# Masked attention driving coupled FitzHugh-Nagumo oscillators integrated by Runge-Kutta steps

A Trainium2 kernel in raw Bass, and a series of changes to it. Each change is traced through the code, then its result is given.

The kernel first runs masked softmax attention for eight batches, adding each output column into `drive` in SBUF, then integrates a coupled oscillator for 512 steps of four stages each. In every stage TensorE multiplies the tanh of the state, split into two fp16 parts, by the coupling matrix, also split in two, with one PSUM bank per column chunk and stage parity. VectorE transposes each product, forms the next stage's state and the remaining tanh part, and does the slow variable's algebra between these; ScalarE computes tanh, the first tanh part and the square. The small state arrays are slices of `xb`, the buffer that held `x` during attention. Order between engines comes from explicit semaphores, and a vector instruction that reads an earlier vector result relies on a wait whose count was raised by, or leads back through another engine to, that write or a later vector instruction.

## The inputs

The reference program's inputs, by name, type and shape:

~~~text
x: float32 [8, 512, 1024]
cond_2048: float32 [8, 1024]
L0_cond_Wq: float32 [16, 512, 32]
L0_cond_Wk: float32 [16, 512, 32]
L0_cond_Wv: float32 [16, 512, 32]
L0_cond_Wo: float32 [512, 512]
L1_cond_coupling: float32 [1024, 1024]
L1_cond_bias: float32 [1024]
~~~

## The kernel

This version passes the check below.

~~~python
import concourse.bass as bass
from concourse import mybir
from contextlib import ExitStack
F32 = mybir.dt.float32
F16 = mybir.dt.float16
I32 = mybir.dt.int32
ALU = mybir.AluOpType
ACT = mybir.ActivationFunctionType
AX = mybir.AxisListType
P = 128
B = 8
T = 512
N = 1024
NC = N // P
KT = T // P
DK = 32
VROW = 2 * DK
COLS = NC * B
BANK = 512
NBANK = 8
HALVES = N // BANK
TILES = BANK // P
MASKED = -1e30
DT, EPS, ALPHA, BETA, CLAMP = 0.01, 0.08, 0.7, 0.8, 20.0
SHIFT = ALPHA / BETA
STAGES = 4
STEPS = T
RISE = DT / 2 * EPS
STEP = [DT / 2, DT / 2, DT, DT / 6]
THIRD = 5592405 / 2 ** 24
G1 = [1 - BETA * RISE, 1.0, 0.0]
G2 = [1 - BETA * RISE * G1[0], -BETA * RISE * G1[1], 1.0]
G3 = [1 - 2 * BETA * RISE * G2[0], -2 * BETA * RISE * G2[1], -2 * BETA * RISE * G2[2]]
P_SUM = [(k == 0) + 2 * G1[k] + 2 * G2[k] + G3[k] for k in range(3)]
Q_SUM = [-DT * RISE * G2[0], 1 - DT * RISE * G2[1], 2 - DT * RISE * G2[2]]
CHUNKS = [(0, 2), (2, 5), (5, 8)]
NCH = len(CHUNKS)
ORDER = [(0, 0), (0, 1), (0, 2), (1, 0), (1, 1), (2, 0), (1, 2), (2, 1), (2, 2)]
PARTS = 2
FIRST, REST = range(PARTS)
SQ = 32
STRIPS = P // SQ
ROWS = PARTS * B
PE_STAGES = 2
UNROLLED = 2
TANH_SCALE = 4096.0
COUP_EXP = 14
DRIVE_LOADS = 8
MATRICES = 4
FILLED = MATRICES + 8
STORE_STEPS = 32
def build(nc, x, x_pt, cond, cond_p, wq, wk, wv, wo, coupling_t, bias_p, out_pt):
    ctx = ExitStack()
    with ctx:
        def sb(name, shape, dt=F32):
            return ctx.enter_context(nc.sbuf_tensor(name, shape, dt))
        def sem(name):
            return ctx.enter_context(nc.semaphore(name))
        drive = sb("drive", [P, T + 2, COLS])
        steps = drive[:, 1:1 + T, :]
        drive_cols = drive[:, :, :].rearrange("p t c -> p (t c)")
        coup = sb("coup", [P, NC, PARTS, STRIPS, NC, SQ], F16)
        tanh_parts = sb("tanh_parts", [P, 2, NC, ROWS], F16)
        turned_sums = sb("turned_sums", [P, NC, SQ])
        xb = sb("xb", [P, KT, N])
        w_qkv = sb("w_qkv", [P, KT, 3 * DK])
        q_aug = sb("q_aug", [P, N])
        k_aug = sb("k_aug", [P, N])
        head_t = sb("head_t", [P, BANK])
        wo_sum = sb("wo_sum", [P, T])
        mask_v = sb("mask_v", [P, N])
        mask_bc = mask_v[0:DK + 1, :]
        v_t = mask_v[VROW:VROW + DK, :]
        v_sb = sb("v_sb", [P, NC, DK])
        probs = sb("probs", [P, 2, N])
        probs_t = sb("probs_t", [P, NC, BANK])
        neg_max = sb("neg_max", [P, NC])
        row_sum = sb("row_sum", [P, NC])
        inv_sum = sb("inv_sum", [P, NC])
        row_scale = sb("row_scale", [P, NC])
        ident = sb("ident", [P, P])
        stack = sb("stack", [P, P // DK, DK])
        stack_sum = sb("stack_sum", [P, DK])
        ones_row = sb("ones_row", [1, P])
        col_max = sb("col_max", [P, NC])
        all_max = sb("all_max", [P, 1])
        top = sb("top", [1, 1])
        power = sb("power", [P, 1])
        inv_power = sb("inv_power", [P, 1])
        coup_scale = sb("coup_scale", [P, 1])
        cond_sb = sb("cond_sb", [P, NC, B])
        bias_sb = sb("bias_sb", [P, NC])
        step_scale = sb("step_scale", [P, STAGES])
        states = iter(range(0, KT * N, COLS))
        def state():
            first = next(states)
            return xb[:, :, :].rearrange("p c n -> p (c n)")[:, first:first + COLS]
        q_st = [state() for s in range(STAGES)]
        q_raw = state()
        tanh_sb = state()
        square = state()
        square0 = state()
        cubic = state()
        base = state()
        z = state()
        z2 = state()
        z3 = state()
        z_first_part = state()
        forecast = state()
        drive_step = state()
        less_q = state()
        tanh_hat = state()
        p_st = state()
        p_raw = state()
        bias_b = state()
        drive_b = state()
        drive_p = state()
        g0 = state()
        y = state()
        y_less = state()
        q_share = state()
        rise = [state() for k in (1, 2)]
        q_sum = [state() for k in range(3)]
        p_sum = [state() for k in range(4)]
        z_rest = state()
        ps = ctx.enter_context(nc.psum_tensor("ps", [P, NBANK, BANK], F32))
        score_ps = [ps[:, 0:2, :].rearrange("p a n -> p (a n)"), ps[:, 2:4, :].rearrange("p a n -> p (a n)")]
        turn_ps = [ps[:, 4, :], ps[:, 5, :]]
        head_ps = ps[:, 6, :]
        out_ps = [ps[:, 7, :], ps[:, 6, :]]
        qkv_ps = score_ps[0]
        small_ps = ps[:, 7, :]
        coup_loaded = [sem(f"coup_loaded{c}") for c in range(NC)]
        consts_loaded = sem("consts_loaded")
        wo_loaded = sem("wo_loaded")
        drive_loaded = sem("drive_loaded")
        x_loaded = sem("x_loaded")
        mask_loaded = sem("mask_loaded")
        stored = sem("stored")
        pool_ready = sem("pool_ready")
        stack_ready = sem("stack_ready")
        wo_summed = sem("wo_summed")
        wo_ready = sem("wo_ready")
        maxes_ready = sem("maxes_ready")
        max_turned = sem("max_turned")
        top_ready = sem("top_ready")
        max_spread = sem("max_spread")
        scale_ready = sem("scale_ready")
        coup_high = sem("coup_high")
        coup_low = sem("coup_low")
        setup = sem("setup")
        qkv_done = sem("qkv_done")
        q_ready = sem("q_ready")
        k_ready = sem("k_ready")
        v_copied = sem("v_copied")
        mask_row_ready = sem("mask_row_ready")
        v_turned = sem("v_turned")
        v_ready = sem("v_ready")
        scores_done = sem("scores_done")
        max_ready = sem("max_ready")
        probs_ready = sem("probs_ready")
        turned = [sem("turned0"), sem("turned1")]
        turned_copied = [sem("turned_copied0"), sem("turned_copied1")]
        head_done = sem("head_done")
        head_ready = sem("head_ready")
        inv_ready = sem("inv_ready")
        row_scale_ready = sem("row_scale_ready")
        out_done = sem("out_done")
        out_added = sem("out_added")
        product_done = [sem(f"product_done{j}") for j in range(NCH)]
        product_turned = [sem(f"product_turned{j}") for j in range(NCH)]
        q_next = [sem(f"q_next{j}") for j in range(NCH)]
        tanh_ready = [sem(f"tanh_ready{j}") for j in range(NCH)]
        first_ready = [sem(f"first_ready{j}") for j in range(NCH)]
        rest_ready = [sem(f"rest_ready{j}") for j in range(NCH)]
        start_ready = sem("start_ready")
        start_done = sem("start_done")
        start_turned = sem("start_turned")
        forecast_ready = sem("forecast_ready")
        hat_ready = sem("hat_ready")
        square_ready = sem("square_ready")
        cubic_ready = sem("cubic_ready")
        base_ready = sem("base_ready")
        z_ready = sem("z_ready")
        z_rest_ready = sem("z_rest_ready")
        p_ready = sem("p_ready")
        q_share_ready = sem("q_share_ready")
        clipped = sem("clipped")
        traced = sem("traced")
        drive_p_ready = sem("drive_p_ready")
        def cols(t, blocks):
            return t[:, B * blocks[0]:B * blocks[1]]
        def by_block(t, blocks):
            return cols(t, blocks).rearrange("p (c b) -> p c b", b=B)
        def product(stage, j):
            w = CHUNKS[j][1] - CHUNKS[j][0]
            return ps[:, NCH * (stage % 2) + j, 0:w * SQ]
        def turned_sum(j, part):
            return turned_sums[:, CHUNKS[j][0]:CHUNKS[j][1], B * part:B * (part + 1)]
        def first_sums():
            return turned_sums[:, :, B * FIRST:B * (FIRST + 1)]
        def all_blocks(t):
            return t.rearrange("p (c b) -> p c b", b=B)
        def tanh_part(parity, j, part):
            return tanh_parts[:, parity, CHUNKS[j][0]:CHUNKS[j][1], B * part:B * (part + 1)]
        def coup_stage(c):
            first = T - (NC - c) * N // COLS
            return steps[:, first:first + N // COLS, :].rearrange("p t c -> p (t c)")
        def coup_strip(c, g):
            return coup_stage(c).rearrange("p (c g i) -> p g c i", g=STRIPS, i=SQ)[:, g, :, :]
        def wait_if_any(engine, semaphore, count):
            if not (isinstance(count, int) and count == 0):
                engine.wait_ge(semaphore, count)
        block = ctx.enter_context(nc.Block())
        @block.sync
        def _(sp):
            for i, w in enumerate((wq, wk, wv)):
                sp.dma_start(w_qkv[:, :, DK * i:DK * (i + 1)],
                             w.rearrange("(c p) d -> p c d", p=P)).then_inc(consts_loaded, 16)
            sp.dma_start(cond_sb[:, :, :], cond_p).then_inc(consts_loaded, 16)
            sp.dma_start(bias_sb[:, :], bias_p).then_inc(consts_loaded, 16)
            def load(b):
                wait_if_any(sp, qkv_done, b)
                sp.dma_start(xb[:, :, :], x[bass.ds(b, 1), :, :].rearrange("o (c p) n -> p (o c) n", p=P))\
                  .then_inc(x_loaded, 16)
                wait_if_any(sp, k_ready, b)
                wait_if_any(sp, mask_row_ready, b)
                sp.dma_start(mask_bc[:, :], cond[bass.ds(b, 1), :].broadcast_to([DK + 1, N]))\
                  .then_inc(mask_loaded, 16)
            load(0)
            for c in range(NC):
                sp.dma_start(coup_stage(c), coupling_t[P * c:P * (c + 1), :]).then_inc(coup_loaded[c], 16)
            for i in range(DRIVE_LOADS):
                if i == DRIVE_LOADS - DRIVE_LOADS // 4:
                    sp.wait_ge(coup_high, NC)
                    sp.wait_ge(coup_low, NC)
                s = slice(i * T // DRIVE_LOADS, (i + 1) * T // DRIVE_LOADS)
                sp.dma_start(steps[:, s, :], x_pt[:, s, :]).then_inc(drive_loaded, 16)
            with sp.Fori(1, B) as b:
                load(b)
            with sp.Fori(0, T // STORE_STEPS) as i:
                sp.wait_ge(traced, i * STORE_STEPS + (1 + STORE_STEPS))
                sp.dma_start(out_pt[:, bass.ds(i * STORE_STEPS, STORE_STEPS), :],
                             steps[:, bass.ds(i * STORE_STEPS, STORE_STEPS), :]).then_inc(stored, 16)
            sp.wait_ge(stored, 16 * (T // STORE_STEPS))
        @block.gpsimd
        def _(pool):
            nc.gpsimd.memset(ident[:, :], 0.0).then_inc(pool_ready, 1)
            pool.wait_ge(pool_ready, 1)
            nc.gpsimd.memset(stack[:, :, :], 0.0).then_inc(pool_ready, 1)
            pool.wait_ge(pool_ready, 2)
            nc.gpsimd.affine_select(out=ident[:, :], in_=ident[:, :], compare_op=ALU.not_equal, fill=1.0,
                                    base=0, pattern=[[-1, P]], channel_multiplier=1).then_inc(pool_ready, 1)
            pool.wait_ge(pool_ready, 3)
            nc.gpsimd.affine_select(out=stack[:, :, :], in_=stack[:, :, :], compare_op=ALU.not_equal,
                                    fill=1.0, base=0, pattern=[[-DK, P // DK], [-1, DK]],
                                    channel_multiplier=1).then_inc(pool_ready, 1)
            fills = [(wo_sum[:, :], 0.0), (ones_row[:, :], 1.0), (head_t[:, :], 0.0),
                     (q_aug[:, :], 0.0), (k_aug[:, :], 0.0), (q_aug[DK:DK + 1, :], 1.0),
                     (drive[:, 0, :], 0.0), (drive[:, 1 + T, :], 0.0)]
            for i, (buffer, value) in enumerate(fills):
                pool.wait_ge(pool_ready, 4 + i)
                nc.gpsimd.memset(buffer, value).then_inc(pool_ready, 1)
        @block.scalar
        def _(act):
            act.dma_start(probs[:, :, :].rearrange("p a (c n) -> p (a c) n", n=T),
                          wo.rearrange("(c p) n -> p c n", p=P)).then_inc(wo_loaded, 16)
            def copy_turned(b, t):
                act.wait_ge(turned[1], b * NC + (t + 1))
                q0 = P * (t % TILES)
                if t % TILES == 0:
                    wait_if_any(act, head_done, b * HALVES + t // TILES)
                nc.scalar.activation(probs_t[:, 4:8, q0:q0 + P],
                                     turn_ps[1].rearrange("p (k q) -> p k q", q=P), ACT.Copy)\
                  .then_inc(turned_copied[1], 1)
            def copy_q_v(b):
                act.wait_ge(qkv_done, b + 1)
                nc.scalar.activation(q_aug[0:DK, :], qkv_ps[0:DK, :], ACT.Copy).then_inc(q_ready, 1)
                nc.scalar.activation(v_t[:, :], qkv_ps[2 * DK:3 * DK, :], ACT.Copy).then_inc(v_copied, 1)
            def copy_head(b, half):
                act.wait_ge(head_done, b * HALVES + (half + 1))
                wait_if_any(act, out_done, b * NC + TILES * half)
                nc.scalar.activation(head_t[0:DK, :], head_ps[0:DK, :], ACT.Copy).then_inc(head_ready, 1)
            def attend(b, more):
                for t in range(NC):
                    act.wait_ge(max_ready, b * NC + (t + 1))
                    if t < 2:
                        wait_if_any(act, turned[1], b * NC)
                    else:
                        act.wait_ge(turned[1], b * NC + (t - 1))
                    nc.scalar.activation(probs[:, t % 2, :], score_ps[t % 2], ACT.Exp,
                                         bias=neg_max[:, t:t + 1],
                                         accum_out=row_sum[:, t:t + 1]).then_inc(probs_ready, 1)
                    if t == TILES + 1:
                        copy_head(b, 0)
                    if t >= 1:
                        copy_turned(b, t - 1)
                if more:
                    copy_q_v(b + 1)
                copy_turned(b, NC - 1)
                copy_head(b, 1)
            act.wait_ge(pool_ready, FILLED)
            copy_q_v(0)
            act.wait_ge(scale_ready, 1)
            for c in range(NC):
                for g in range(STRIPS):
                    last = nc.scalar.activation(coup[:, c, 0, g, :, :], coup_strip(c, g), ACT.Copy,
                                                scale=coup_scale[:, 0:1])
                last.then_inc(coup_high, 1)
            attend(0, True)
            with act.Fori(1, B - 1) as b:
                attend(b, True)
            attend(B - 1, False)
            def tanh(q, j, count):
                act.wait_ge(q_next[j], count)
                nc.scalar.activation(cols(tanh_sb, CHUNKS[j]), cols(q, CHUNKS[j]), ACT.Tanh)\
                  .then_inc(tanh_ready[j], 1)
            def first_part_as_now(parity, j, count):
                act.wait_ge(tanh_ready[j], count)
                nc.scalar.activation(tanh_part(parity, j, FIRST), by_block(tanh_sb, CHUNKS[j]), ACT.Copy,
                                     scale=TANH_SCALE).then_inc(first_ready[j], 1)
            def first_part_from_forecast(parity, factor, forecasts, made):
                act.wait_ge(forecast_ready, forecasts)
                nc.scalar.activation(tanh_hat[:, :], forecast[:, :], ACT.Tanh, scale=factor)\
                  .then_inc(hat_ready, 1)
                act.wait_ge(hat_ready, forecasts)
                act.wait_ge(rest_ready[NCH - 1], made)
                for j in range(NCH):
                    nc.scalar.activation(tanh_part(parity, j, FIRST), by_block(tanh_hat, CHUNKS[j]), ACT.Copy,
                                         scale=TANH_SCALE).then_inc(first_ready[j], 1)
            for j in range(NCH):
                tanh(q_st[0], j, 1)
            for j in range(NCH):
                act.wait_ge(tanh_ready[j], 1)
                nc.scalar.activation(tanh_part(1, j, FIRST), by_block(tanh_sb, CHUNKS[j]), ACT.Copy,
                                     scale=TANH_SCALE).then_inc(start_ready, 1)
            for j in range(NCH):
                first_part_as_now(0, j, 1)
            nc.scalar.activation(square[:, :], q_st[0][:, :], ACT.Square).then_inc(square_ready, 1)
            with act.Fori(1, 1 + STAGES * STEPS, STAGES * UNROLLED) as now:
                for u in range(STAGES * UNROLLED):
                    s = u % STAGES
                    following = (s + 1) % STAGES
                    parity = following % 2
                    made = act.snap(now + 1)
                    q = q_st[following] if following else q_raw
                    for j in range(NCH):
                        tanh(q, j, made)
                        if following % 2 == 1:
                            first_part_as_now(parity, j, made)
                    if following == 0:
                        act.wait_ge(clipped, act.snap(now >> 2))
                    nc.scalar.activation(square[:, :], q_st[following][:, :], ACT.Square).then_inc(square_ready, 1)
                    if following % 2 == 1:
                        first_part_from_forecast(1 - parity, 2.0 if following == 1 else 1.5, act.snap(made >> 1), made)
                    if s == 0:
                        nc.scalar.activation(q_share[:, :], q_st[0][:, :], ACT.Copy, scale=1 - THIRD)\
                          .then_inc(q_share_ready, STAGES)
                    now = made
        @block.tensor
        def _(pe):
            pe.wait_ge(stack_ready, 1)
            pe.wait_ge(wo_loaded, 16)
            wo_rows = probs[:, :, :].rearrange("p a (c n) -> p (a c) n", n=T)
            for c in range(KT):
                last = nc.tensor.matmul(head_ps[0:DK, :], stack_sum[:, :], wo_rows[:, c, :],
                                        start=(c == 0), stop=(c == KT - 1))
            last.then_inc(wo_summed, 1)
            def scores(b, t):
                if t == 1:
                    wait_if_any(pe, probs_ready, b * NC)
                if t >= 2:
                    pe.wait_ge(probs_ready, b * NC + (t - 1))
                for h in range(HALVES):
                    last = nc.tensor.matmul(score_ps[t % 2][:, BANK * h:BANK * (h + 1)],
                                            q_aug[:, P * t:P * (t + 1)], k_aug[:, BANK * h:BANK * (h + 1)],
                                            start=True, stop=True)
                last.then_inc(scores_done, 1)
            def turn(b, t):
                pe.wait_ge(probs_ready, b * NC + (t + 1))
                for h in range(2):
                    if t == 0 and h == 0:
                        pe.wait_ge(v_ready, b + 1)
                    elif t == 0:
                        wait_if_any(pe, turned_copied[h], b * NC)
                    else:
                        pe.wait_ge(turned_copied[h], b * NC + t)
                    for k in range(4):
                        kb = 4 * h + k
                        last = nc.tensor.transpose(turn_ps[h][:, P * k:P * (k + 1)],
                                                   probs[:, t % 2, P * kb:P * (kb + 1)], ident[:, :])
                    last.then_inc(turned[h], 1)
            def head(b, half):
                for h in range(2):
                    pe.wait_ge(turned_copied[h], b * NC + TILES * (half + 1))
                if half == 0:
                    wait_if_any(pe, out_added, b * NC)
                else:
                    pe.wait_ge(out_added, b * NC + TILES)
                for k in range(NC):
                    last = nc.tensor.matmul(head_ps[0:DK, :], v_sb[:, k, :], probs_t[:, k, :],
                                            start=(k == 0), stop=(k == NC - 1))
                last.then_inc(head_done, 1)
            def output(b, t):
                pe.wait_ge(head_ready, b * HALVES + (t // TILES + 1))
                if t % TILES >= 2:
                    pe.wait_ge(out_added, b * NC + (t - 1))
                q0 = P * (t % TILES)
                nc.tensor.matmul(out_ps[t % 2], head_t[:, q0:q0 + P], wo_sum[:, :], start=True, stop=True)\
                  .then_inc(out_done, 1)
            def project(b):
                pe.wait_ge(x_loaded, b * 16 + 16)
                if not isinstance(b, int) or b > 0:
                    pe.wait_ge(probs_ready, b * NC - 1)
                for h in range(HALVES):
                    for c in range(KT):
                        last = nc.tensor.matmul(qkv_ps[0:3 * DK, BANK * h:BANK * (h + 1)], w_qkv[:, c, :],
                                                xb[:, c, BANK * h:BANK * (h + 1)],
                                                start=(c == 0), stop=(c == KT - 1))
                last.then_inc(qkv_done, 1)
            def attend(b, more):
                pe.wait_ge(v_copied, b + 1)
                wait_if_any(pe, turned_copied[0], b * NC)
                pe.wait_ge(q_ready, b + 1)
                pe.wait_ge(k_ready, b + 1)
                pe.wait_ge(mask_row_ready, b + 1)
                scores(b, 0)
                for c in range(NC):
                    last = nc.tensor.transpose(turn_ps[0][:, DK * c:DK * (c + 1)],
                                               v_t[:, P * c:P * (c + 1)],
                                               ident[VROW:VROW + DK, VROW:VROW + DK])
                last.then_inc(v_turned, 1)
                for t in range(1, NC):
                    scores(b, t)
                    if t == TILES + 1:
                        head(b, 0)
                    turn(b, t - 1)
                    if t > TILES + 1:
                        output(b, t - TILES - 2)
                if more:
                    project(b + 1)
                turn(b, NC - 1)
                for t in range(2, TILES):
                    output(b, t)
                head(b, 1)
                for t in range(TILES, NC):
                    output(b, t)
            pe.wait_ge(consts_loaded, 16 * 5)
            project(0)
            pe.wait_ge(maxes_ready, 2)
            pe.wait_ge(pool_ready, FILLED)
            nc.tensor.transpose(small_ps[0:1, 0:P], all_max[:, :], ident[:, :]).then_inc(max_turned, 1)
            pe.wait_ge(top_ready, 1)
            nc.tensor.matmul(small_ps[:, 0:1], ones_row[:, :], top[:, :], start=True, stop=True)\
              .then_inc(max_spread, 1)
            pe.wait_ge(wo_ready, 1)
            attend(0, True)
            with pe.Fori(1, B - 1) as b:
                attend(b, True)
            attend(B - 1, False)
            def products(s, kj, j, begins, ends):
                n0, n1 = CHUNKS[j]
                for k in range(*CHUNKS[kj]):
                    for part in range(PARTS):
                        for g in range(STRIPS):
                            last = nc.tensor.matmul(
                                product(s, j)[SQ * g:SQ * g + ROWS, :],
                                tanh_parts[:, s % 2, k, :],
                                coup[:, k, part, g, n0:n1, :].rearrange("p c i -> p (c i)"),
                                start=begins and k == CHUNKS[kj][0] and part == 0,
                                stop=ends and k == CHUNKS[kj][1] - 1 and part == PARTS - 1,
                                tile_position=(0, SQ * g), skip_group_check=True)
                return last
            pe.wait_ge(start_ready, NCH + 1)
            for kj, j in ORDER:
                last = products(1, kj, j, kj == 0, kj == NCH - 1)
            last.then_inc(start_done, 1)
            with pe.Fori(1, 1 + STAGES * STEPS, PE_STAGES) as now:
                for s in range(PE_STAGES):
                    seen = [False] * NCH
                    left = [NCH] * NCH
                    for place, (kj, j) in enumerate(ORDER):
                        if not seen[kj]:
                            pe.wait_ge(first_ready[kj], now)
                            pe.wait_ge(rest_ready[kj], now)
                            seen[kj] = True
                        left[j] -= 1
                        last = products(s, kj, j, left[j] == NCH - 1, left[j] == 0)
                        if left[j] == 0:
                            last.then_inc(product_done[j], 1)
                        if place == len(ORDER) // 2:
                            after = pe.snap(now + 1)
                    now = after
        @block.vector
        def _(dve):
            V = nc.vector
            def axpy(out, a, factor, c, op1=ALU.add):
                return V.scalar_tensor_tensor(out=out, in0=a, scalar=factor, in1=c, op0=ALU.mult, op1=op1)
            dve.wait_ge(pool_ready, MATRICES)
            V.tensor_reduce(stack_sum[:, :], stack[:, :, :].rearrange("p i d -> p d i"), AX.X, ALU.add)\
             .then_inc(stack_ready, 1)
            dve.wait_ge(wo_summed, 1)
            dve.wait_ge(pool_ready, MATRICES + 1)
            V.tensor_copy(wo_sum[0:DK, :], head_ps[0:DK, :]).then_inc(wo_ready, 1)
            def row_max(b, t):
                dve.wait_ge(scores_done, b * NC + (t + 1))
                V.tensor_reduce(neg_max[:, t:t + 1], score_ps[t % 2], AX.X, ALU.max, negate=True)\
                 .then_inc(max_ready, 1)
            def copy_turned_low(b, t):
                dve.wait_ge(turned[0], b * NC + (t + 1))
                q0 = P * (t % TILES)
                if t % TILES == 0:
                    wait_if_any(dve, head_done, b * HALVES + t // TILES)
                V.tensor_copy(probs_t[:, 0:4, q0:q0 + P], turn_ps[0].rearrange("p (k q) -> p k q", q=P))\
                 .then_inc(turned_copied[0], 1)
            def scale_rows(b, half):
                r = slice(TILES * half, TILES * (half + 1))
                dve.wait_ge(probs_ready, b * NC + TILES * (half + 1))
                V.reciprocal(inv_sum[:, r], row_sum[:, r]).then_inc(inv_ready, 1)
                dve.wait_ge(inv_ready, b * HALVES + (half + 1))
                V.tensor_tensor(row_scale[:, r].rearrange("p (c o) -> p c o", o=1),
                                inv_sum[:, r].rearrange("p (c o) -> p c o", o=1),
                                cond_sb[:, r, bass.ds(b, 1)], ALU.mult).then_inc(row_scale_ready, 1)
            def add_output(b, t):
                dve.wait_ge(out_done, b * NC + (t + 1))
                dve.wait_ge(row_scale_ready, b * HALVES + (t // TILES + 1))
                column = steps[:, :, bass.ds(b + B * t, 1)].rearrange("p t o -> p (t o)")
                axpy(column, out_ps[t % 2], row_scale[:, t:t + 1], column).then_inc(out_added, 1)
            dve.wait_ge(consts_loaded, 16 * 5)
            dve.wait_ge(pool_ready, FILLED)
            def scale_k(b):
                dve.wait_ge(qkv_done, b + 1)
                dve.wait_ge(mask_loaded, b * 16 + 16)
                axpy(k_aug[0:DK, :], qkv_ps[DK:2 * DK, :], DK ** -0.5, mask_bc[0:DK, :], ALU.mult)\
                    .then_inc(k_ready, 1)
                V.tensor_scalar(k_aug[DK:DK + 1, :], mask_bc[DK:DK + 1, :], -MASKED, MASKED, ALU.mult, ALU.add)\
                 .then_inc(mask_row_ready, 1)
            def attend(b, more):
                dve.wait_ge(v_turned, b + 1)
                V.tensor_copy(v_sb[:, :, :].rearrange("p c d -> p (c d)"), turn_ps[0][:, 0:NC * DK])\
                 .then_inc(v_ready, 1)
                for t in range(NC):
                    row_max(b, t)
                    if t >= 1:
                        copy_turned_low(b, t - 1)
                    if t == TILES + 1:
                        scale_rows(b, 0)
                    if t > TILES + 1:
                        if isinstance(b, int) and b == 0:
                            dve.wait_ge(drive_loaded, 16 * DRIVE_LOADS)
                        add_output(b, t - TILES - 2)
                if more:
                    scale_k(b + 1)
                copy_turned_low(b, NC - 1)
                for t in range(2, TILES):
                    add_output(b, t)
                scale_rows(b, 1)
                for t in range(TILES, NC):
                    add_output(b, t)
            for c in range(NC):
                dve.wait_ge(coup_loaded[c], 16)
                last = V.tensor_reduce(col_max[:, c:c + 1], coup_stage(c), AX.X, ALU.max,
                                       apply_absolute_value=True)
            last.then_inc(maxes_ready, 1)
            dve.wait_ge(maxes_ready, 1)
            V.tensor_reduce(all_max[:, :], col_max[:, :], AX.X, ALU.max).then_inc(maxes_ready, 1)
            scale_k(0)
            dve.wait_ge(max_turned, 1)
            V.tensor_reduce(top[:, :], small_ps[0:1, 0:P], AX.X, ALU.max).then_inc(top_ready, 1)
            dve.wait_ge(max_spread, 1)
            V.tensor_scalar(all_max[:, :], small_ps[:, 0:1], 2.0 ** -100, 2.0 ** 100, ALU.max, ALU.min)\
             .then_inc(setup, 1)
            dve.wait_ge(setup, 1)
            V.tensor_scalar(power[:, :].bitcast(I32), all_max[:, :].bitcast(I32), 0x7f800000, None,
                            ALU.bitwise_and).then_inc(setup, 1)
            dve.wait_ge(setup, 2)
            V.reciprocal(inv_power[:, :], power[:, :]).then_inc(setup, 1)
            dve.wait_ge(setup, 3)
            V.tensor_scalar(coup_scale[:, :], inv_power[:, :], 2.0 ** COUP_EXP, None, ALU.mult)\
             .then_inc(scale_ready, 1)
            for s in range(STAGES):
                last = V.tensor_scalar(step_scale[:, s:s + 1], power[:, :], 2.0 ** -COUP_EXP,
                                       STEP[s] / TANH_SCALE, ALU.mult, ALU.mult)
            last.then_inc(setup, 1)
            dve.wait_ge(scale_ready, 1)
            for c in range(NC):
                dve.wait_ge(coup_high, c + 1)
                for g in range(STRIPS):
                    last = V.scalar_tensor_tensor(out=coup[:, c, 1, g, :, :], in0=coup_strip(c, g),
                                                  scalar=coup_scale[:, 0:1], in1=coup[:, c, 0, g, :, :],
                                                  op0=ALU.mult, op1=ALU.subtract)
                last.then_inc(coup_low, 1)
            attend(0, True)
            with dve.Fori(1, B - 1) as b:
                attend(b, True)
            attend(B - 1, False)
            V.memset(ps[:, 0:2 * NCH, :].rearrange("p a n -> p (a n)"), 0.0)
            V.memset(tanh_parts[:, 1, :, B * REST:B * (REST + 1)], 0.0).then_inc(start_ready, 1)
            V.tensor_copy(q_st[0][:, :], cond_sb[:, :, :].rearrange("p c b -> p (c b)"))
            V.tensor_scalar(p_st[:, :], cond_sb[:, :, :].rearrange("p c b -> p (c b)"), -SHIFT, None, ALU.add)
            V.memset(z[:, :], 0.0).then_inc(setup, 1)
            dve.wait_ge(setup, 5)
            for c in range(NC):
                last = V.tensor_scalar(cols(bias_b, (c, c + 1)), cols(z, (c, c + 1)), bias_sb[:, c:c + 1],
                                       -SHIFT, ALU.add, ALU.add)
            last.then_inc(setup, 1)
            dve.wait_ge(setup, 6)
            for j in range(NCH):
                V.engine_nop().then_inc(q_next[j], 1)
            V.tensor_tensor(drive_b[:, :], steps[:, 0, :], bias_b[:, :], ALU.add).then_inc(setup, 1)
            dve.wait_ge(setup, 7)
            V.tensor_tensor(drive_p[:, :], drive_b[:, :], p_st[:, :], ALU.subtract).then_inc(setup, 1)
            def turn_product(s, j, now):
                dve.wait_ge(product_done[j], now)
                V.transpose(turned_sums[:, CHUNKS[j][0]:CHUNKS[j][1], :].rearrange("p c r -> p (c r)"),
                            product(s, j)).then_inc(product_turned[j], 1)
            def q_of(s, j, now):
                if j == 0:
                    dve.wait_ge(base_ready, now)
                dve.wait_ge(product_turned[j], now)
                out = q_st[s + 1] if s + 1 < STAGES else q_raw
                axpy(by_block(out, CHUNKS[j]), turned_sum(j, REST), step_scale[:, s:s + 1],
                     by_block(base, CHUNKS[j])).then_inc(q_next[j], 1)
            def rest_of(parity, j, made):
                dve.wait_ge(tanh_ready[j], made)
                axpy(tanh_part(parity, j, REST), by_block(tanh_sb, CHUNKS[j]), TANH_SCALE,
                     tanh_part(1 - parity, j, FIRST), ALU.subtract).then_inc(rest_ready[j], 1)
            def cubic_of(stage, made):
                dve.wait_ge(square_ready, made)
                V.scalar_tensor_tensor(out=cubic[:, :], in0=square[:, :], scalar=-3.0,
                                       in1=q_st[stage][:, :], op0=ALU.add, op1=ALU.mult)\
                 .then_inc(cubic_ready, 1)
            def base_of(stage, made):
                dve.wait_ge(cubic_ready, made)
                axpy(base[:, :], cubic[:, :], -STEP[stage] / 3, z_first_part[:, :]).then_inc(base_ready, 1)
            def with_first_part(stage, out, z_of_stage):
                return axpy(all_blocks(out), first_sums(), step_scale[:, stage:stage + 1], all_blocks(z_of_stage))
            def z_of_first(now=None):
                if now is not None:
                    dve.wait_ge(drive_p_ready, now)
                return axpy(z[:, :], drive_p[:, :], DT / 2, q_st[0][:, :])
            def z_of_second():
                axpy(z2[:, :], g0[:, :], -DT / 2 * RISE, z[:, :])
            def y_of():
                axpy(y[:, :], drive_p[:, :], DT, q_st[0][:, :])
            def y_less_g0():
                axpy(y_less[:, :], g0[:, :], -DT * RISE * G1[0], y[:, :])
            def z_of_third():
                axpy(z3[:, :], rise[0][:, :], -DT * RISE * G1[1], y_less[:, :])
            def rise_of(stage):
                V.tensor_tensor(rise[stage - 1][:, :], q_st[stage][:, :], q_st[0][:, :], ALU.subtract)
            def q_sum_g0():
                axpy(q_sum[0][:, :], g0[:, :], Q_SUM[0] / (DT / 2), drive_p[:, :])
            def q_sum_r1():
                axpy(q_sum[1][:, :], q_sum[0][:, :], DT / 2 / Q_SUM[1], rise[0][:, :])
            def q_sum_r2():
                axpy(q_sum[2][:, :], rise[1][:, :], Q_SUM[2] / Q_SUM[1], q_sum[1][:, :])
            def z_without_last(now):
                dve.wait_ge(q_share_ready, now)
                axpy(z_rest[:, :], q_sum[2][:, :], THIRD * Q_SUM[1], q_share[:, :])
            def z_of_last(now):
                dve.wait_ge(z_rest_ready, now)
                axpy(z_first_part[:, :], q_st[3][:, :], THIRD, z_rest[:, :])
            def forecast_third(made):
                dve.wait_ge(q_next[NCH - 1], made)
                axpy(forecast[:, :], q_st[0][:, :], -0.5, q_st[1][:, :]).then_inc(forecast_ready, 1)
            def drive_step_of(at):
                V.tensor_tensor(drive_step[:, :], drive_cols[:, bass.ds(at + COLS, COLS)],
                                drive_cols[:, bass.ds(at, COLS)], ALU.subtract)
            def less_q_of():
                axpy(less_q[:, :], drive_step[:, :], DT, q_st[0][:, :], ALU.subtract)
            def forecast_first(made):
                dve.wait_ge(q_next[NCH - 1], made)
                axpy(forecast[:, :], less_q[:, :], 1 / 3, q_st[3][:, :]).then_inc(forecast_ready, 1)
            def g0_of():
                axpy(g0[:, :], p_st[:, :], -BETA, q_st[0][:, :])
            def p_sum_g0():
                axpy(p_sum[0][:, :], g0[:, :], P_SUM[0], q_st[0][:, :], ALU.subtract)
            def p_sum_r(k):
                axpy(p_sum[k][:, :], rise[k - 1][:, :], P_SUM[k], p_sum[k - 1][:, :])
            def p_sum_q3():
                V.tensor_tensor(p_sum[3][:, :], p_sum[2][:, :], q_st[3][:, :], ALU.add)
            def p_next():
                axpy(p_raw[:, :], p_sum[3][:, :], DT / 6 * EPS, p_st[:, :])
            def clip_p():
                V.tensor_scalar(p_st[:, :], p_raw[:, :], -CLAMP - SHIFT, CLAMP - SHIFT, ALU.max, ALU.min)\
                 .then_inc(p_ready, STAGES)
            def look_ahead(at):
                V.tensor_tensor(drive_b[:, :], drive_cols[:, bass.ds(at, COLS)], bias_b[:, :], ALU.add)
            def drive_less_p(now):
                dve.wait_ge(p_ready, now)
                V.tensor_tensor(drive_p[:, :], drive_b[:, :], p_st[:, :], ALU.subtract)\
                 .then_inc(drive_p_ready, STAGES)
            def clip_q(made):
                dve.wait_ge(q_next[NCH - 1], made)
                V.tensor_scalar(q_st[0][:, :], q_raw[:, :], -CLAMP, CLAMP, ALU.max, ALU.min)\
                 .then_inc(clipped, 1)
            def trace(at):
                at = drive_cols[:, bass.ds(at, COLS)]
                V.tensor_tensor(at, at, q_st[0][:, :], ALU.add).then_inc(traced, 1)
            dve.wait_ge(setup, 8)
            z_of_first().then_inc(setup, 1)
            for j in range(NCH):
                dve.wait_ge(start_ready, NCH + 1)
                rest_of(0, j, 1)
            cubic_of(0, 1)
            dve.wait_ge(start_done, 1)
            for j in range(NCH):
                last = V.transpose(turned_sums[:, CHUNKS[j][0]:CHUNKS[j][1], :].rearrange("p c r -> p (c r)"),
                                   product(1, j))
            last.then_inc(start_turned, 1)
            dve.wait_ge(setup, 9)
            dve.wait_ge(start_turned, 1)
            with_first_part(0, z_first_part, z).then_inc(setup, 1)
            dve.wait_ge(setup, 10)
            base_of(0, 1)
            g0_of()
            def stage(s, now):
                following = (s + 1) % STAGES
                parity = following % 2
                made = after(now)
                turn_product(s, 0, now)
                if s == 0:
                    y_of()
                if s == 1:
                    z_of_third()
                if s == 2:
                    p_sum_r(2)
                if s == 3:
                    p_next()
                q_of(s, 0, now)
                turn_product(s, 1, now)
                if s == 0:
                    z_of_second()
                if s == 1:
                    p_sum_g0()
                if s == 2:
                    z_without_last(now)
                if s == 3:
                    look_ahead((now + STAGES) * (COLS // STAGES))
                turn_product(s, 2, now)
                q_of(s, 1, now)
                rest_of(parity, 0, made)
                q_of(s, 2, now)
                if s == 0:
                    y_less_g0()
                    q_sum_g0()
                if s == 1:
                    q_sum_r1()
                    p_sum_r(1)
                    drive_step_of((now + 2) * (COLS // STAGES))
                if s == 2:
                    with_first_part(3, z_rest, z_rest).then_inc(z_rest_ready, STAGES)
                    trace((now - 3) * (COLS // STAGES))
                if s == 3:
                    clip_p()
                    clip_q(made)
                    drive_less_p(now)
                rest_of(parity, 1, made)
                rest_of(parity, 2, made)
                if s == 0:
                    forecast_third(made)
                    with_first_part(1, z_first_part, z2)
                    rise_of(1)
                    cubic_of(1, made)
                    base_of(1, made)
                if s == 1:
                    rise_of(2)
                    with_first_part(2, z_first_part, z3)
                    cubic_of(2, made)
                    base_of(2, made)
                    less_q_of()
                    q_sum_r2()
                if s == 2:
                    forecast_first(made)
                    z_of_last(now)
                    p_sum_q3()
                    cubic_of(3, made)
                    base_of(3, made)
                if s == 3:
                    z_of_first(now).then_inc(z_ready, STAGES)
                    g0_of()
                    dve.wait_ge(z_ready, now)
                    with_first_part(0, z_first_part, z)
                    cubic_of(0, made)
                    base_of(0, made)
                return made
            def after(now):
                return now + 1 if isinstance(now, int) else dve.snap(now + 1)
            def steps_until(now):
                return now // STAGES if isinstance(now, int) else dve.snap(now >> 2)
            order = [(s + 1) % STAGES for s in range(STAGES)] * UNROLLED
            stage(0, 1)
            with dve.Fori(2, 2 + STAGES * (STEPS - UNROLLED), STAGES * UNROLLED) as now:
                for s in order:
                    now = stage(s, now)
            now = 2 + STAGES * (STEPS - UNROLLED)
            for s in order[:-1]:
                now = stage(s, now)
            trace(STEPS * COLS)
def kernel(x, cond_2048, L0_cond_Wq, L0_cond_Wk, L0_cond_Wv, L0_cond_Wo, L1_cond_coupling, L1_cond_bias):
    import numpy as np
    import concourse.bacc as bacc
    from concourse.bass_utils import run_bass_kernel_spmd
    x, cond, coupling, bias = (np.asarray(a) for a in (x, cond_2048, L1_cond_coupling, L1_cond_bias))
    arrays = {
        "x": x,
        "x_pt": x.reshape(B, T, NC, P).transpose(3, 1, 2, 0).reshape(P, T, COLS),
        "cond": cond,
        "cond_p": cond.reshape(B, NC, P).transpose(2, 1, 0),
        "wq": np.asarray(L0_cond_Wq)[1],
        "wk": np.asarray(L0_cond_Wk)[1],
        "wv": np.asarray(L0_cond_Wv)[1],
        "wo": np.asarray(L0_cond_Wo),
        "coupling_t": coupling.T,
        "bias_p": bias.reshape(NC, P).T,
    }
    arrays = {k: np.ascontiguousarray(a) for k, a in arrays.items()}
    nc = bacc.Bacc("TRN2", target_bir_lowering=False, num_devices=1,
                   dynamic_dma_scratch_size=1024)
    args = [nc.dram_tensor(f"in_{k}", a.shape, mybir.dt.from_np(a.dtype), kind="ExternalInput").ap()
            for k, a in arrays.items()]
    out = nc.dram_tensor("out_pt", (P, T, COLS), F32, kind="ExternalOutput").ap()
    build(nc, *args, out)
    r = run_bass_kernel_spmd(nc, [{f"in_{k}": a for k, a in arrays.items()}], core_ids=[0])
    got = np.asarray(r.results[0]["out_pt"])
    return np.ascontiguousarray(got.reshape(P, T, NC, B).transpose(3, 1, 2, 0).reshape(B, T, N))
~~~

## The check

Each version is built for the chip and then run in the instruction-level simulator with its race detector on. The run must end, and the outputs must be finite and agree with the reference within bounds. A version can fail by a data race (a PSUM bank conflict among them), a semaphore race, a deadlock, NaN or inf, wrong values, a read of memory that it has not written, or a refusal by the build. The simulator fills memory that was never written with NaN and refuses most reads of bytes that still belong to an earlier tile.

## Change 1, to the kernel above

~~~diff
--- before.py
+++ after.py
@@ -33,9 +33,9 @@
 G3 = [1 - 2 * BETA * RISE * G2[0], -2 * BETA * RISE * G2[1], -2 * BETA * RISE * G2[2]]
 P_SUM = [(k == 0) + 2 * G1[k] + 2 * G2[k] + G3[k] for k in range(3)]
 Q_SUM = [-DT * RISE * G2[0], 1 - DT * RISE * G2[1], 2 - DT * RISE * G2[2]]
-CHUNKS = [(0, 2), (2, 5), (5, 8)]
+CHUNKS = [(0, 3), (3, 8)]
 NCH = len(CHUNKS)
-ORDER = [(0, 0), (0, 1), (0, 2), (1, 0), (1, 1), (2, 0), (1, 2), (2, 1), (2, 2)]
+ORDER = [(0, 0), (0, 1), (1, 0), (1, 1)]
 PARTS = 2
 FIRST, REST = range(PARTS)
 SQ = 32
@@ -729,20 +729,19 @@
                 if s == 3:
                     p_next()
                 q_of(s, 0, now)
-                turn_product(s, 1, now)
                 if s == 0:
                     z_of_second()
                 if s == 1:
                     p_sum_g0()
                 if s == 2:
-                    z_without_last(now)
+                    p_sum_r(2)
                 if s == 3:
                     look_ahead((now + STAGES) * (COLS // STAGES))
-                turn_product(s, 2, now)
+                turn_product(s, 1, now)
+                rest_of(parity, 0, made)
                 q_of(s, 1, now)
-                rest_of(parity, 0, made)
-                q_of(s, 2, now)
                 if s == 0:
+                    z_of_second()
                     y_less_g0()
                     q_sum_g0()
                 if s == 1:
@@ -757,7 +756,6 @@
                     clip_q(made)
                     drive_less_p(now)
                 rest_of(parity, 1, made)
-                rest_of(parity, 2, made)
                 if s == 0:
                     forecast_third(made)
                     with_first_part(1, z_first_part, z2)
~~~

The change splits the column blocks into two chunks instead of three, drops the third chunk's calls in `stage`, moves `rest_of(parity, 0, made)` up, calls `z_of_second` twice and replaces `z_without_last(now)` with `p_sum_r(2)`. Two things are to be checked: whether `z_rest` is freshly written each step before `with_first_part(3, z_rest, z_rest)` reads it, and whether the repeated `z_of_second` leaves `z2` unchanged.

`z_without_last(now)` fills `z_rest` from `q_sum[2]` and `q_share`, and the diff removes its only call from stage 2. What remains is `with_first_part(3, z_rest, z_rest)`, which adds each step's sums to the old contents, so `z_rest` is never fresh. This gives wrong numbers from stage 2 on; stage 0 of the first step runs earlier.

Both calls of `z_of_second` read `g0` and `z`, which nothing writes between them, so `z2` receives the same bits twice. The first write is ordered: `q_of(0, 1, now)` waits for `product_turned[1]`, raised by a transpose issued after that write. The second write is issued after this `q_of`. `rest_of(parity, 1, made)` then waits for `tanh_ready[1]` and `forecast_third(made)` for `q_next[1]`, and both counts lead back to `q_of`, one instruction too early.

`with_first_part(1, z_first_part, z2)` therefore reads `z2` with its latest write unordered, a data race. Identical bits would leave a chip's `z2` unharmed; the stale `z_rest` would still spoil its output.

Verdict: it fails with a data race.

Result: the version failed with a data race.

~~~text
RaceCondition: Single-core race (core 0)
READ(xb) without proper synchronization with prior op WRITE(xb) which is DVE instruction #334, but this READ is only synchronized with DVE instructions through #333.
Prior Instruction I-1931 : DVE TensorScalarPtr out=[dt.float32@xb_set+704:[[4096, 128], [1, 64]]] in=[dt.float32@xb_set+1472:[[4096, 128], [1, 64]], -0.0000020000000000000003, dt.float32@xb_set+640:[[4096, 128], [1, 64]]] op0=AluOpType.mult reverse0=False op1=AluOpType.add reverse1=False apply_transpose=False is_tensor_scalar_addr=False is_scalar_tensor_tensor=True is_tensor_tensor_scan=False negate_second_output=False 
[cut]
~~~

## Change 2, to the kernel above

~~~diff
--- before.py
+++ after.py
@@ -33,9 +33,9 @@
 G3 = [1 - 2 * BETA * RISE * G2[0], -2 * BETA * RISE * G2[1], -2 * BETA * RISE * G2[2]]
 P_SUM = [(k == 0) + 2 * G1[k] + 2 * G2[k] + G3[k] for k in range(3)]
 Q_SUM = [-DT * RISE * G2[0], 1 - DT * RISE * G2[1], 2 - DT * RISE * G2[2]]
-CHUNKS = [(0, 2), (2, 5), (5, 8)]
+CHUNKS = [(0, 3), (3, 8)]
 NCH = len(CHUNKS)
-ORDER = [(0, 0), (0, 1), (0, 2), (1, 0), (1, 1), (2, 0), (1, 2), (2, 1), (2, 2)]
+ORDER = [(0, 0), (0, 1), (1, 0), (1, 1)]
 PARTS = 2
 FIRST, REST = range(PARTS)
 SQ = 32
@@ -721,15 +721,14 @@
                 made = after(now)
                 turn_product(s, 0, now)
                 if s == 0:
-                    y_of()
+                    g0_of()
                 if s == 1:
                     z_of_third()
                 if s == 2:
-                    p_sum_r(2)
+                    z_without_last(now)
                 if s == 3:
                     p_next()
                 q_of(s, 0, now)
-                turn_product(s, 1, now)
                 if s == 0:
                     z_of_second()
                 if s == 1:
@@ -738,10 +737,9 @@
                     z_without_last(now)
                 if s == 3:
                     look_ahead((now + STAGES) * (COLS // STAGES))
-                turn_product(s, 2, now)
+                turn_product(s, 1, now)
+                rest_of(parity, 0, made)
                 q_of(s, 1, now)
-                rest_of(parity, 0, made)
-                q_of(s, 2, now)
                 if s == 0:
                     y_less_g0()
                     q_sum_g0()
@@ -757,7 +755,6 @@
                     clip_q(made)
                     drive_less_p(now)
                 rest_of(parity, 1, made)
-                rest_of(parity, 2, made)
                 if s == 0:
                     forecast_third(made)
                     with_first_part(1, z_first_part, z2)
~~~

The change goes from three chunks to two, replaces `y_of()` with `g0_of()` in stage 0 and `p_sum_r(2)` with an earlier `z_without_last(now)` in stage 2, and moves `rest_of(parity, 0, made)` up. Two things are to be checked: whether `y` is written each step before `y_less_g0` reads it, and whether `p_sum[2]` is written each step before `p_sum_q3` reads it.

`y_of()` had the only call that writes `y`, and stage 0 now calls `g0_of()` there. `y_less_g0` reads what the load of `x` left in that slice of `xb`: written memory, but wrong numbers. `p_sum_r(2)` has no call left either, so `p_sum_q3` adds to a `p_sum[2]` that was never computed. Both reads come later than the second vector instruction of `stage(0, 1)`.

The prologue ends with `with_first_part(0, z_first_part, z).then_inc(setup, 1)`, `dve.wait_ge(setup, 10)`, `base_of(0, 1)` and `g0_of()`. That `g0_of` writes `g0` and raises nothing. `turn_product(0, 0, 1)` waits for `product_done[0]`, which rests on `rest_ready` counts raised before the `with_first_part`. Then stage 0's `g0_of()` writes `g0` again.

The newest vector instruction under any wait is the one that brought `setup` to 10, two before the prologue's `g0_of`. The two writes of `g0` are unordered, a data race. `p_st` and `q_st[0]` do not change between them, so a chip would store the same values; the lost `y` and `p_sum[2]` would harm it.

Verdict: it fails with a data race.

Result: the version failed with a data race.

~~~text
RaceCondition: Single-core race (core 0)
WRITE(xb) without proper synchronization with prior op WRITE(xb) which is DVE instruction #326, but this WRITE is only synchronized with DVE instructions through #324.
Prior Instruction I-1917 : DVE TensorScalarPtr out=[dt.float32@xb_set+1472:[[4096, 128], [1, 64]]] in=[dt.float32@xb_set+1152:[[4096, 128], [1, 64]], -0.8, dt.float32@xb_set:[[4096, 128], [1, 64]]] op0=AluOpType.mult reverse0=False op1=AluOpType.add reverse1=False apply_transpose=False is_tensor_scalar_addr=False is_scalar_tensor_tensor=True is_tensor_tensor_scan=False negate_second_output=False 
[cut]
~~~

## Change 3, to the kernel above

~~~diff
--- before.py
+++ after.py
@@ -33,9 +33,9 @@
 G3 = [1 - 2 * BETA * RISE * G2[0], -2 * BETA * RISE * G2[1], -2 * BETA * RISE * G2[2]]
 P_SUM = [(k == 0) + 2 * G1[k] + 2 * G2[k] + G3[k] for k in range(3)]
 Q_SUM = [-DT * RISE * G2[0], 1 - DT * RISE * G2[1], 2 - DT * RISE * G2[2]]
-CHUNKS = [(0, 2), (2, 5), (5, 8)]
+CHUNKS = [(0, 3), (3, 8)]
 NCH = len(CHUNKS)
-ORDER = [(0, 0), (0, 1), (0, 2), (1, 0), (1, 1), (2, 0), (1, 2), (2, 1), (2, 2)]
+ORDER = [(0, 0), (0, 1), (1, 0), (1, 1)]
 PARTS = 2
 FIRST, REST = range(PARTS)
 SQ = 32
@@ -182,6 +182,7 @@
         cubic_ready = sem("cubic_ready")
         base_ready = sem("base_ready")
         z_ready = sem("z_ready")
+        z2_ready = sem("z2_ready")
         z_rest_ready = sem("z_rest_ready")
         p_ready = sem("p_ready")
         q_share_ready = sem("q_share_ready")
@@ -640,7 +641,7 @@
                     dve.wait_ge(drive_p_ready, now)
                 return axpy(z[:, :], drive_p[:, :], DT / 2, q_st[0][:, :])
             def z_of_second():
-                axpy(z2[:, :], g0[:, :], -DT / 2 * RISE, z[:, :])
+                axpy(z2[:, :], g0[:, :], -DT / 2 * RISE, z[:, :]).then_inc(z2_ready, STAGES)
             def y_of():
                 axpy(y[:, :], drive_p[:, :], DT, q_st[0][:, :])
             def y_less_g0():
@@ -714,35 +715,33 @@
             with_first_part(0, z_first_part, z).then_inc(setup, 1)
             dve.wait_ge(setup, 10)
             base_of(0, 1)
-            g0_of()
             def stage(s, now):
                 following = (s + 1) % STAGES
                 parity = following % 2
                 made = after(now)
                 turn_product(s, 0, now)
                 if s == 0:
-                    y_of()
+                    g0_of()
                 if s == 1:
                     z_of_third()
                 if s == 2:
-                    p_sum_r(2)
+                    z_without_last(now)
                 if s == 3:
                     p_next()
                 q_of(s, 0, now)
-                turn_product(s, 1, now)
                 if s == 0:
-                    z_of_second()
+                    y_of()
                 if s == 1:
                     p_sum_g0()
                 if s == 2:
-                    z_without_last(now)
+                    p_sum_r(2)
                 if s == 3:
                     look_ahead((now + STAGES) * (COLS // STAGES))
-                turn_product(s, 2, now)
+                turn_product(s, 1, now)
+                rest_of(parity, 0, made)
                 q_of(s, 1, now)
-                rest_of(parity, 0, made)
-                q_of(s, 2, now)
                 if s == 0:
+                    z_of_second()
                     y_less_g0()
                     q_sum_g0()
                 if s == 1:
@@ -757,13 +756,13 @@
                     clip_q(made)
                     drive_less_p(now)
                 rest_of(parity, 1, made)
-                rest_of(parity, 2, made)
                 if s == 0:
                     forecast_third(made)
+                    dve.wait_ge(z2_ready, now)
                     with_first_part(1, z_first_part, z2)
-                    rise_of(1)
                     cubic_of(1, made)
                     base_of(1, made)
+                    rise_of(1)
                 if s == 1:
                     rise_of(2)
                     with_first_part(2, z_first_part, z3)
@@ -774,15 +773,14 @@
                 if s == 2:
                     forecast_first(made)
                     z_of_last(now)
-                    p_sum_q3()
                     cubic_of(3, made)
                     base_of(3, made)
+                    p_sum_q3()
                 if s == 3:
                     z_of_first(now).then_inc(z_ready, STAGES)
-                    g0_of()
+                    cubic_of(0, made)
                     dve.wait_ge(z_ready, now)
                     with_first_part(0, z_first_part, z)
-                    cubic_of(0, made)
                     base_of(0, made)
                 return made
             def after(now):
~~~

The change goes from three chunks to two, adds `z2_ready`, moves `g0_of` into stage 0, and reorders several vector operations within the stages. Two things are to be checked: whether the write of `rise[0]` by `rise_of(1)` is complete before `z_of_third` reads it, and whether the write of `z_first_part` in stage 3 is complete before `base_of(0, made)` reads it.

Stage 0 now ends with `cubic_of(1, made)`, `base_of(1, made)`, `rise_of(1)`. The `cubic_ready` wait in `base_of` covers vector work through `cubic_of`; `rise_of(1)` writes `rise[0]` after that and raises nothing. Stage 1 opens with `turn_product(1, 0, now)`, whose `product_done[0]` rests on `rest_ready` counts raised before `forecast_third(made)`. Next `z_of_third()` reads `rise[0]`, ahead of the `product_turned[0]` wait in `q_of(1, 0, now)`. No wait covers the write, a data race. The Trainium skill's VectorE page measured that one intervening vector operation removes such a stale read, and the transpose intervenes, so by that measurement a chip is unharmed at this place.

In stage 3 `cubic_of(0, made)` precedes `with_first_part(0, z_first_part, z)`, so the `cubic_ready` wait in `base_of(0, made)` stops short of the write of `z_first_part`, and the read follows directly: a second race. The reads of `q_sum[2]` in stage 2 and `p_sum[3]` in stage 3 also precede their covering waits. All of these run after stage 1, so `rise[0]` is met first.

Verdict: it fails with a data race.

Result: the version failed with a data race.

~~~text
RaceCondition: Single-core race (core 0)
READ(xb) without proper synchronization with prior op WRITE(xb) which is DVE instruction #341, but this READ is only synchronized with DVE instructions through #339.
Prior Instruction I-1943 : DVE TensorTensor out=[dt.float32@xb_set+1728:[[4096, 128], [1, 64]]] in=[dt.float32@xb_set+64:[[4096, 128], [1, 64]], dt.float32@xb_set:[[4096, 128], [1, 64]]] op=AluOpType.subtract 
Current Instruction I-1951 : DVE TensorScalarPtr out=[dt.float32@xb_set+768:[[4096, 128], [1, 64]]] in=[dt.float32@xb_set+1728:[[4096, 128], [1, 64]], -0.000004000000000000001, dt.float32@xb_set+1600:[[4096, 128], [1, 64]]] op0=AluOpType.mult reverse0=False op1=AluOpType.add reverse1=False apply_transpose=False is_tensor_scalar_addr=False is_scalar_tensor_tensor=True is_tensor_tensor_scan=False negate_second_output=False 
~~~

## Change 4, to the kernel above

~~~diff
--- before.py
+++ after.py
@@ -33,9 +33,9 @@
 G3 = [1 - 2 * BETA * RISE * G2[0], -2 * BETA * RISE * G2[1], -2 * BETA * RISE * G2[2]]
 P_SUM = [(k == 0) + 2 * G1[k] + 2 * G2[k] + G3[k] for k in range(3)]
 Q_SUM = [-DT * RISE * G2[0], 1 - DT * RISE * G2[1], 2 - DT * RISE * G2[2]]
-CHUNKS = [(0, 2), (2, 5), (5, 8)]
+CHUNKS = [(0, 3), (3, 8)]
 NCH = len(CHUNKS)
-ORDER = [(0, 0), (0, 1), (0, 2), (1, 0), (1, 1), (2, 0), (1, 2), (2, 1), (2, 2)]
+ORDER = [(0, 0), (0, 1), (1, 0), (1, 1)]
 PARTS = 2
 FIRST, REST = range(PARTS)
 SQ = 32
@@ -182,6 +182,7 @@
         cubic_ready = sem("cubic_ready")
         base_ready = sem("base_ready")
         z_ready = sem("z_ready")
+        z2_ready = sem("z2_ready")
         z_rest_ready = sem("z_rest_ready")
         p_ready = sem("p_ready")
         q_share_ready = sem("q_share_ready")
@@ -729,7 +730,6 @@
                 if s == 3:
                     p_next()
                 q_of(s, 0, now)
-                turn_product(s, 1, now)
                 if s == 0:
                     z_of_second()
                 if s == 1:
@@ -738,10 +738,9 @@
                     z_without_last(now)
                 if s == 3:
                     look_ahead((now + STAGES) * (COLS // STAGES))
-                turn_product(s, 2, now)
+                turn_product(s, 1, now)
+                rest_of(parity, 0, made)
                 q_of(s, 1, now)
-                rest_of(parity, 0, made)
-                q_of(s, 2, now)
                 if s == 0:
                     y_less_g0()
                     q_sum_g0()
@@ -757,7 +756,6 @@
                     clip_q(made)
                     drive_less_p(now)
                 rest_of(parity, 1, made)
-                rest_of(parity, 2, made)
                 if s == 0:
                     forecast_third(made)
                     with_first_part(1, z_first_part, z2)
~~~

The change splits the column blocks into two chunks instead of three, shortens `ORDER` and the `stage` calls to match, moves `rest_of(parity, 0, made)` before `q_of(s, 1, now)`, and declares `z2_ready`. Two things are to be checked: whether `tanh_ready[0]` can reach `made` before `q_next[1]` is raised, and whether each `product` fits its bank and all NCH-dependent counts agree with two chunks.

ScalarE takes a stage's chunks in turn. `tanh(q, 0, made)` waits only for `q_next[0]`, raised by `q_of(s, 0, now)` before `rest_of(parity, 0, made)` is issued, and it raises `tanh_ready[0]` before ScalarE waits for `q_next[1]`. ScalarE's waits before that belong to the previous stage, whose vector lines are already issued. The early `rest_of` therefore gets its count and `q_of(s, 1, now)` follows. It writes the tanh parity `(s + 1) % 2`, while stage `s` multiplies the other.

Chunks of 3 and 5 blocks make products 96 and 160 columns wide, under a bank's 512, in banks 0 to 3, which the memset over `0:2 * NCH` clears. `start_ready` receives two increments from ScalarE and one from VectorE, matching `NCH + 1`. `ORDER` names each `j` twice, so `left[j]` goes to 1, then 0: one start and one stop in each strip, and one `product_done[j]`. With one transpose fewer, `p_sum_g0` and `z_without_last` still precede `turn_product(s, 1, now)`, and their readers follow the `product_turned[1]` wait in `q_of(s, 1, now)`.

Verdict: it passes the check.

Result: the version passed the check.

## Change 5, on top of change 4

This one passes the check and is taken as given; a later change starts from it.

~~~diff
--- before.py
+++ after.py
@@ -182,7 +182,6 @@
         cubic_ready = sem("cubic_ready")
         base_ready = sem("base_ready")
         z_ready = sem("z_ready")
-        z2_ready = sem("z2_ready")
         z_rest_ready = sem("z_rest_ready")
         p_ready = sem("p_ready")
         q_share_ready = sem("q_share_ready")
~~~

## Change 6, on top of change 4

~~~diff
--- before.py
+++ after.py
@@ -641,7 +641,7 @@
                     dve.wait_ge(drive_p_ready, now)
                 return axpy(z[:, :], drive_p[:, :], DT / 2, q_st[0][:, :])
             def z_of_second():
-                axpy(z2[:, :], g0[:, :], -DT / 2 * RISE, z[:, :])
+                axpy(z2[:, :], g0[:, :], -DT / 2 * RISE, z[:, :]).then_inc(z2_ready, STAGES)
             def y_of():
                 axpy(y[:, :], drive_p[:, :], DT, q_st[0][:, :])
             def y_less_g0():
@@ -715,14 +715,13 @@
             with_first_part(0, z_first_part, z).then_inc(setup, 1)
             dve.wait_ge(setup, 10)
             base_of(0, 1)
-            g0_of()
             def stage(s, now):
                 following = (s + 1) % STAGES
                 parity = following % 2
                 made = after(now)
                 turn_product(s, 0, now)
                 if s == 0:
-                    y_of()
+                    g0_of()
                 if s == 1:
                     z_of_third()
                 if s == 2:
@@ -731,7 +730,7 @@
                     p_next()
                 q_of(s, 0, now)
                 if s == 0:
-                    z_of_second()
+                    y_of()
                 if s == 1:
                     p_sum_g0()
                 if s == 2:
@@ -742,6 +741,7 @@
                 rest_of(parity, 0, made)
                 q_of(s, 1, now)
                 if s == 0:
+                    z_of_second()
                     y_less_g0()
                     q_sum_g0()
                 if s == 1:
@@ -758,6 +758,7 @@
                 rest_of(parity, 1, made)
                 if s == 0:
                     forecast_third(made)
+                    dve.wait_ge(z2_ready, now)
                     with_first_part(1, z_first_part, z2)
                     rise_of(1)
                     cubic_of(1, made)
@@ -777,10 +778,9 @@
                     base_of(3, made)
                 if s == 3:
                     z_of_first(now).then_inc(z_ready, STAGES)
-                    g0_of()
+                    cubic_of(0, made)
                     dve.wait_ge(z_ready, now)
                     with_first_part(0, z_first_part, z)
-                    cubic_of(0, made)
                     base_of(0, made)
                 return made
             def after(now):
~~~

The change moves `g0_of`, `y_of` and `z_of_second` to later places, guards `z2` with `z2_ready`, and puts `cubic_of(0, made)` ahead of the `z_ready` wait in stage 3. Two things are to be checked: whether `z2_ready` reaches `now` only after the current step's `z_of_second`, and whether stage 3's write of `z_first_part` is complete before `base_of(0, made)` reads it.

`z_of_second` adds `STAGES`, which is 4, to `z2_ready` once per step. In step k, counted from 0, stage 0 has `now` equal to 4k + 1. Earlier steps leave the count at 4k, one short, and this step's call makes it 4k + 4, so the wait passes only after the current write of `z2`. The moved `g0_of` and `y_of` both precede `turn_product(0, 1, now)`, and `q_of(0, 1, now)` waits for that transpose before `z_of_second` and `y_less_g0` read their results.

Stage 3 now issues `z_of_first(now)`, `cubic_of(0, made)`, the `z_ready` wait, `with_first_part(0, z_first_part, z)` and `base_of(0, made)`. The `z_ready` wait covers `z`. `with_first_part` raises no semaphore, and `base_of` waits for `cubic_ready`, a count raised by an instruction issued before `with_first_part`.

So `base_of` reads `z_first_part` as the very next vector instruction with nothing ordering it behind the write. The Trainium skill's VectorE page states that the drain between consecutive operations does not make such a read safe. This is a data race, reached in the first step's stage 3.

Verdict: it fails with a data race.

Result: the version failed with a data race.

~~~text
RaceCondition: Single-core race (core 0)
READ(xb) without proper synchronization with prior op WRITE(xb) which is DVE instruction #387, but this READ is only synchronized with DVE instructions through #386.
Prior Instruction I-2061 : DVE TensorScalarPtr wait:S[z_ready]>=R[DVE_tmp_1967] out=[dt.float32@xb_set+832:[[4096, 128], [1, 64]]] in=[dt.float32@turned_sums_set:[[256, 128], [32, 8], [1, 8]], dt.float32@step_scale_set:[[4, 128], [1, 1]], dt.float32@xb_set+640:[[4096, 128], [1, 64]]] op0=AluOpType.mult reverse0=False op1=AluOpType.add reverse1=False apply_transpose=False is_tensor_scalar_addr=False is_scalar_tensor_tensor=True is_tensor_tensor_scan=False negate_second_output=False 
[cut]
~~~

## Change 7, on top of change 5

~~~diff
--- before.py
+++ after.py
@@ -178,6 +178,8 @@
         start_turned = sem("start_turned")
         forecast_ready = sem("forecast_ready")
         hat_ready = sem("hat_ready")
+        drive_step_ready = sem("drive_step_ready")
+        drive_b_ready = sem("drive_b_ready")
         square_ready = sem("square_ready")
         cubic_ready = sem("cubic_ready")
         base_ready = sem("base_ready")
@@ -261,6 +263,24 @@
             for i, (buffer, value) in enumerate(fills):
                 pool.wait_ge(pool_ready, 4 + i)
                 nc.gpsimd.memset(buffer, value).then_inc(pool_ready, 1)
+            pool.wait_ge(setup, 8)
+            with pool.Fori(0, STEPS) as i:
+                second = pool.snap(i * STAGES + 2)
+                third = pool.snap(i * STAGES + 3)
+                at = i * COLS
+                pool.wait_ge(product_done[0], second)
+                traced_at = drive_cols[:, bass.ds(at, COLS)]
+                nc.gpsimd.tensor_tensor(traced_at, traced_at, q_st[0][:, :], ALU.add).then_inc(traced, 1)
+                pool.wait_ge(product_done[1], second)
+                nc.gpsimd.tensor_tensor(drive_step[:, :], drive_cols[:, bass.ds(at + 2 * COLS, COLS)],
+                                        drive_cols[:, bass.ds(at + COLS, COLS)], ALU.subtract)\
+                  .then_inc(drive_step_ready, STAGES)
+                pool.wait_ge(product_done[1], third)
+                nc.gpsimd.tensor_tensor(drive_b[:, :], drive_cols[:, bass.ds(at + 2 * COLS, COLS)], bias_b[:, :],
+                                        ALU.add).then_inc(drive_b_ready, STAGES)
+            pool.wait_ge(clipped, STEPS)
+            traced_at = drive_cols[:, STEPS * COLS:(STEPS + 1) * COLS]
+            nc.gpsimd.tensor_tensor(traced_at, traced_at, q_st[0][:, :], ALU.add).then_inc(traced, 1)
         @block.scalar
         def _(act):
             act.dma_start(probs[:, :, :].rearrange("p a (c n) -> p (a c) n", n=T),
@@ -664,10 +684,8 @@
             def forecast_third(made):
                 dve.wait_ge(q_next[NCH - 1], made)
                 axpy(forecast[:, :], q_st[0][:, :], -0.5, q_st[1][:, :]).then_inc(forecast_ready, 1)
-            def drive_step_of(at):
-                V.tensor_tensor(drive_step[:, :], drive_cols[:, bass.ds(at + COLS, COLS)],
-                                drive_cols[:, bass.ds(at, COLS)], ALU.subtract)
-            def less_q_of():
+            def less_q_of(now):
+                dve.wait_ge(drive_step_ready, now)
                 axpy(less_q[:, :], drive_step[:, :], DT, q_st[0][:, :], ALU.subtract)
             def forecast_first(made):
                 dve.wait_ge(q_next[NCH - 1], made)
@@ -685,19 +703,16 @@
             def clip_p():
                 V.tensor_scalar(p_st[:, :], p_raw[:, :], -CLAMP - SHIFT, CLAMP - SHIFT, ALU.max, ALU.min)\
                  .then_inc(p_ready, STAGES)
-            def look_ahead(at):
-                V.tensor_tensor(drive_b[:, :], drive_cols[:, bass.ds(at, COLS)], bias_b[:, :], ALU.add)
             def drive_less_p(now):
+                dve.wait_ge(drive_b_ready, now)
                 dve.wait_ge(p_ready, now)
                 V.tensor_tensor(drive_p[:, :], drive_b[:, :], p_st[:, :], ALU.subtract)\
                  .then_inc(drive_p_ready, STAGES)
-            def clip_q(made):
+            def clip_q(now, made):
+                dve.wait_ge(traced, steps_until(now))
                 dve.wait_ge(q_next[NCH - 1], made)
                 V.tensor_scalar(q_st[0][:, :], q_raw[:, :], -CLAMP, CLAMP, ALU.max, ALU.min)\
                  .then_inc(clipped, 1)
-            def trace(at):
-                at = drive_cols[:, bass.ds(at, COLS)]
-                V.tensor_tensor(at, at, q_st[0][:, :], ALU.add).then_inc(traced, 1)
             dve.wait_ge(setup, 8)
             z_of_first().then_inc(setup, 1)
             for j in range(NCH):
@@ -735,8 +750,6 @@
                     p_sum_g0()
                 if s == 2:
                     z_without_last(now)
-                if s == 3:
-                    look_ahead((now + STAGES) * (COLS // STAGES))
                 turn_product(s, 1, now)
                 rest_of(parity, 0, made)
                 q_of(s, 1, now)
@@ -746,13 +759,11 @@
                 if s == 1:
                     q_sum_r1()
                     p_sum_r(1)
-                    drive_step_of((now + 2) * (COLS // STAGES))
                 if s == 2:
                     with_first_part(3, z_rest, z_rest).then_inc(z_rest_ready, STAGES)
-                    trace((now - 3) * (COLS // STAGES))
                 if s == 3:
                     clip_p()
-                    clip_q(made)
+                    clip_q(now, made)
                     drive_less_p(now)
                 rest_of(parity, 1, made)
                 if s == 0:
@@ -766,7 +777,7 @@
                     with_first_part(2, z_first_part, z3)
                     cubic_of(2, made)
                     base_of(2, made)
-                    less_q_of()
+                    less_q_of(now)
                     q_sum_r2()
                 if s == 2:
                     forecast_first(made)
@@ -794,7 +805,6 @@
             now = 2 + STAGES * (STEPS - UNROLLED)
             for s in order[:-1]:
                 now = stage(s, now)
-            trace(STEPS * COLS)
 def kernel(x, cond_2048, L0_cond_Wq, L0_cond_Wk, L0_cond_Wv, L0_cond_Wo, L1_cond_coupling, L1_cond_bias):
     import numpy as np
     import concourse.bacc as bacc
~~~

The change moves the trace, `drive_step` and `drive_b` computations from the vector engine to a GPSIMD loop, adding `drive_step_ready`, `drive_b_ready` and a `traced` wait in `clip_q`. Two things are to be checked: whether that wait holds `clip_q` until the current step's GPSIMD read of `q_st[0]` is done, and whether the `product_done` waits keep GPSIMD from overwriting `drive_step` or `drive_b` before their last reads.

In step i, counted from 0, GPSIMD waits for `product_done[0]` at 4i + 2, reads `q_st[0]` and raises `traced` to i + 1. That product needs `rest_ready` at 4i + 2, raised in stage 0 after the previous step's `clip_q`, so the state is current. Stage 3 has `now` = 4i + 4, so `steps_until(now)` is i + 1 and `clip_q` waits for this very trace. The trace needs nothing from this step's `clip_q`, so no circle forms.

`drive_step` is written once `product_done[1]` reaches 4i + 2, and `drive_b` at 4i + 3. These rest on `rest_ready` counts from stages 0 and 1 of step i, behind the previous step's `less_q_of` and `drive_less_p` on VectorE, a strict FIFO by the Trainium skill's PSUM page. For i = 0, `pool.wait_ge(setup, 8)` covers the prologue's read of `drive_b`. In the other direction, both ready counts go from 4i to 4i + 4 against waits for 4i + 2 and 4i + 4. The final trace waits for `clipped` at 512 and makes `traced` 513, the last store's count.

Verdict: it passes the check.

Result: the version passed the check.
